# A change to a kernel

A Trainium2 kernel in raw Bass. Each change is traced through the code before it is run; then its result is given, and at the end why.

## The inputs

From the reference program:

~~~python
kernel_name = 'mk_macaron_d1_jaxref_r8_5e2197'
~~~

The reference program's inputs, by name, type and shape:

~~~text
L0_attn_x: float32 [2, 512, 256]
L0_attn_wq: float32 [2048, 256]
L0_attn_wk: float32 [512, 256]
L0_attn_wv: float32 [512, 256]
L0_attn_wo: float32 [256, 2048]
L0_ffn_gate_w: float32 [32, 256]
L0_ffn_Wg: float32 [32, 256, 96]
L0_ffn_Wu: float32 [32, 256, 96]
L0_ffn_Wd: float32 [32, 96, 256]
L0_ffn_cWg: float32 [16, 256, 128]
L0_ffn_cWu: float32 [16, 256, 128]
L0_ffn_cWd: float32 [16, 128, 256]
~~~

## The kernel

This version passes the check below. Parts that the changes do not touch are left out, as marked.

~~~python
import numpy as np
import concourse.bass as bass
from concourse import mybir
from contextlib import ExitStack
P = 128
B, S, D = 2, 512, 256
T = B * S
TT = T // P
SB = S // P
KD = D // P
H, HKV, DH = 16, 4, 128
GROUPS = H // HKV
E, TOP_K, MI = 32, 4, 96
NCH, CI = 16, 128
SMALL_SCALE = 0.05
EPS = 1e-5
PAIRS = TT * TOP_K
SLOT_TILES = PAIRS + E - 1
MIN_TILES = T * TOP_K // P
GROUP = 2
QW = SLOT_TILES + 1
LOAD = 4
XG, YB, ZB = 4, 4, 6
LAG = 8
RELOAD = 12
WI = MI + CI
EXP_COLS = KD * 2 * MI
CH_COLS = KD * 2 * CI + D
def macaron_kernel(nc, x_in, gate, w_exp, w_ch, w_down, wq, wk, wv, wo, decay, cos, sin, ident, tri, iotas, iota16, scan_keep, out):
    f32, f16, i32, u32 = mybir.dt.float32, mybir.dt.float16, mybir.dt.int32, mybir.dt.uint32
    f32r = mybir.dt.float32r
    ALU = mybir.AluOpType
    ACT = mybir.ActivationFunctionType
    AX = mybir.AxisListType
    ctx = ExitStack()
    with ctx:
        def sb(name, shape, dt=f32):
            return ctx.enter_context(nc.sbuf_tensor(name, shape, dt))
        def sem(name):
            return ctx.enter_context(nc.semaphore(name))
        def sems(name, n):
            return [sem(f"{name}{i}") for i in range(n)]
        xn_dram = [nc.dram_tensor(f"xn_dram{l}", (T, D), f32).ap() for l in range(2)]
        z_dram = [nc.dram_tensor(f"z_dram{l}", ((T * TOP_K + SLOT_TILES * P), D), f32).ap() for l in range(2)]
        w_ch_sb = sb("w_ch_sb", [P, NCH * CH_COLS])
        w_down_sb = sb("w_down_sb", [MI, E * D])
        gate_sb = sb("gate_sb", [P, KD, E])
# ... lines 48 to 50 left out
        ident_sb = sb("ident_sb", [P, P])
# ... lines 52 to 59 left out
        iota16_sb = sb("iota16_sb", [P, P], f16)
# ... lines 61 to 85 left out
        slot_ri = sb("slot_ri", [P, TT * TOP_K], i32)
        slot_q = sb("slot_q", [P, TT * TOP_K])
        slot_r = sb("slot_r", [P, TT * TOP_K])
# ... lines 89 to 120 left out
        with nc.sbuf_tensor("w_exp_sb", [P, E * EXP_COLS], f32) as w_exp_sb:
# ... lines 122 to 146 left out
        z_sb = [room.rearrange("p (k d) -> p k d", d=D) for room in z_rooms]
        hot_r = rope[:, :, :].rearrange("p a s -> p (a s)").bitcast(f16).rearrange("p (n r) -> p n r", r=P)
        hot_q = v_all[:, :].bitcast(f16).rearrange("p (n q) -> p n q", q=QW)
        slot_pick = oT_all[:, :].rearrange("p (t k e) -> p t k e", t=TT, k=TOP_K)
        dest_hot = kqT[:, 0, 0:TOP_K * QW].rearrange("p (k q) -> p k q", q=QW)
        bank = [ctx.enter_context(nc.psum_tensor(f"bank{i}", [P, 512], f32)) for i in range(8)]
        xT_ps = [bank[0], bank[1]]
        logit_ps = [bank[2 + i % 6] for i in range(TT)]
        rank_ps, tot_ps, ids_ps, tile_ps = bank[3], bank[4], bank[5], bank[6]
        h_ps, aT_ps, y_ps = [bank[2], bank[3]], [bank[4], bank[5]], [bank[6], bank[7]]
        o_ps, sc_ps = bank[1], [bank[2], bank[3]]
        res_ps = [bank[4 + i // 2][:, (i % 2) * D:(i % 2 + 1) * D] for i in range(TT)]
        const_in = sem("const_in")
        x_loaded = sems("x_loaded", TT)
        w_in = sems("w_in", NCH)
        dve_step = sem("dve_step")
        rvar_ready, rstd_ready = sem("rvar_ready"), sem("rstd_ready")
        xn_ready, xnT_mm, xnT_copied = sem("xn_ready"), sem("xnT_mm"), sem("xnT_copied")
        xn_stored = sems("xn_stored", 2)
        logits_mm = sem("logits_mm")
        top_ready, index_ready, rel_ready, exp_ready = sem("top_ready"), sem("index_ready"), sem("rel_ready"), sem("exp_ready")
        member_ready, rank_mm = sem("member_ready"), sem("rank_mm")
        used_ready = sem("used_ready")
        hot_ready, tile_e_ready, tile_e_mm = sem("hot_ready"), sem("tile_e_ready"), sem("tile_e_mm")
        ids_mm, ids_ready, tiles_ready, dest_ready = sem("ids_mm"), sem("ids_ready"), sem("tiles_ready"), sem("dest_ready")
        w_split_hi, w_split, xnT_split, o_split = sem("w_split_hi"), sem("w_split"), sem("xnT_split"), sem("o_split")
        w_reloaded = sem("w_reloaded")
        w_ready = sem("w_ready")
        xg_used = sems("xg_used", XG)
        xg_ready = [sems(f"xg_ready{l}_", XG) for l in range(2)]
        y_scattered = [sems(f"y_scattered{l}_", YB) for l in range(2)]
        results_stored = sem("results_stored")
        xgT_ready = sems("xgT_ready", 2)
        h_mm, silu_ready, act_ready = sems("h_mm", 2), sems("silu_ready", 2), sems("act_ready", 2)
        actT_mm, actT_ready = sems("actT_mm", 2), sems("actT_ready", 2)
        y_mm, y_copied = sems("y_mm", 2), sem("y_copied")
        z_in, z_scaled, x_part = sems("z_in", ZB), sem("z_scaled"), sem("x_part")
        x_done = sem("x_done")
        out_stored = sem("out_stored")
        kv_in, wq_in, wo_in, decay_in = sem("kv_in"), sems("wq_in", 2), sems("wo_in", 2), sems("decay_in", 2)
        v_copied = sem("v_copied")
        proj_mm, rope_read, roped = sem("proj_mm"), sem("rope_read"), sem("roped")
        scores_mm, masked = sem("scores_mm"), sems("masked", 2)
        pv_mm, o_copied, wo_mm = sem("pv_mm"), sem("o_copied"), sem("wo_mm")
        x2_copied = sem("x2_copied")
        N_CONST = 6
        def slot_of(l, t, buffers=2):
            n = l * SLOT_TILES + t
            return n % buffers, n // buffers
        def uses(l, t, s, buffers):
            return (l * SLOT_TILES + t - s + buffers - 1) // buffers
        def skip(eng, l, t, rings):
            for ring in rings:
                for s, signal in enumerate(ring):
                    eng.wait_ge(signal, uses(l, t, s, len(ring)))
                    left = uses(l + 1, 0, s, len(ring)) - uses(l, t, s, len(ring))
                    if left:
                        eng.sem_inc(signal, left)
        def tiles_used(eng, l):
            eng.wait_ge(used_ready, l + 1)
            return eng.value_load(n_used[0:1, 0:1], min_val=MIN_TILES, max_val=SLOT_TILES)
        def grouped(eng, used, tiles, drain, t=MIN_TILES):
            if t >= SLOT_TILES:
                drain(SLOT_TILES)
                return
            end = min(t + GROUP, SLOT_TILES)
            with eng.If(used > t):
                tiles(t, end)
                grouped(eng, used, tiles, drain, end)
            with eng.Else():
                drain(t)
        UNITS, GU = H * B, GROUPS * B
        def projections(n, place):
            g, m = n // GU, n % GU
            if n < 0:
                return [("q", 0, 0), ("k", 0, 0), ("v", 0, 0), ("k", 0, 1), ("v", 0, 1)]
            if place == "scores":
                return [("q", n + 1, (n + 1) % B)] if n + 1 < UNITS else []
            if g + 1 < HKV and 2 <= m < 6:
                return [("v" if m < 4 else "k", g + 1, m % 2)]
            return []
        def splits(n):
            if n < 0:
                return [("q", 0), ("k", 0)]
            found = [("o", n // 2)] if n % 2 == 0 else [("q", (n + 3) // 2)] if n + 3 < UNITS else []
            if n == 0:
                found.append(("q", 1))
            if n % GU == 3 and n // GU + 1 < HKV:
                found.append(("k", n // GU + 1))
            return found
        def split_buffer(key):
            kind, n = key
            return (kind, 0 if kind == "k" else n % 2)
        split_order = [key for n in range(-1, UNITS) for key in splits(n)]
        order = projections(-1, None)
        for n in range(UNITS):
            order += projections(n, "scores") + projections(n, "behind")
        rotated = [p for p in order if p[0] != "v"]
        copied = [p for p in order if p[0] == "v"]
        proj_bank = [bank[a] for a in (2, 3, 6, 1, 0)] + [bank[0]] * (len(order) - 5)
        block = ctx.enter_context(nc.Block())
        def load_results(sp, l, between=None):
            sp.wait_ge(results_stored, l + 1)
            for i in range(TT):
                n = l * TT + i
                if between and i == ZB:
                    between()
                if n >= ZB:
                    sp.wait_ge(x_done, n - ZB + 1)
                sp.dma_start(z_sb[n % ZB], z_dram[l][i * P * TOP_K:(i + 1) * P * TOP_K, :]
                             .rearrange("(p k) d -> p k d", k=TOP_K)).then_inc(z_in[n % ZB], 16)
        @block.sync
        def _(sp):
            for i in range(TT):
                sp.dma_start(x_sb[:, i, :], x_in[i * P:(i + 1) * P, :]).then_inc(x_loaded[i], 16)
                if i == 1:
                    sp.dma_start(ident_sb[:], ident[:, :]).then_inc(const_in, 16)
                    sp.dma_start(gate_sb[:], gate[:, :, :]).then_inc(const_in, 16)
            sp.dma_start(tri_sb[:], tri[:, :, :]).then_inc(const_in, 16)
            sp.dma_start(iota16_sb[:], iota16[:, :]).then_inc(const_in, 16)
            sp.dma_start(iotas_sb[:], iotas[:, :]).then_inc(const_in, 16)
            sp.dma_start(scan_keep_sb[:], scan_keep[:, :]).then_inc(const_in, 16)
            for i in range(TT):
                for c in (2 * i, 2 * i + 1):
                    if c >= NCH - XG:
                        sp.wait_ge(xg_ready[0][c - (NCH - XG)], 16)
                    sp.dma_start(w_exp_sb[:, 2 * c * EXP_COLS:2 * (c + 1) * EXP_COLS], w_exp[c, :, :]).then_inc(w_in[c], 16)
                    sp.dma_start(w_ch_sb[:, c * CH_COLS:(c + 1) * CH_COLS], w_ch[c, :, :]).then_inc(w_in[c], 16)
                    sp.dma_start(w_down_sb[:, c * 2 * D:(c + 1) * 2 * D], w_down[c, :, :]).then_inc(w_in[c], 16)
            for c in range(NCH):
                sp.wait_ge(w_in[c], 48)
                sp.sem_inc(w_ready, 1)
            def load_kv(g):
                if g >= 1:
                    sp.wait_ge(proj_mm, max(order.index((kind, g - 1, 1)) for kind in "kv") + 1)
                sp.dma_start(wk_sb, wk[g, :, :]).then_inc(kv_in, 16)
                sp.dma_start(wv_sb, wv[g, :, :]).then_inc(kv_in, 16)
            def load_head(h):
                u = h % 2
                if h >= 2:
                    sp.wait_ge(proj_mm, order.index(("q", 2 * (h - 2) + 1, 1)) + 1)
                sp.dma_start(wq_sb[u], wq[h, :, :]).then_inc(wq_in[u], 16)
                if h >= 2:
                    sp.wait_ge(masked[1], 2 * 2 * (h - 1))
                sp.dma_start(decay_sb[u], decay[h, :, :]).then_inc(decay_in[u], 16)
                if h >= 2:
                    sp.wait_ge(wo_mm, 2 * (h - 1))
                sp.dma_start(wo_sb[u], wo[h, :, :]).then_inc(wo_in[u], 16)
            def first_loads():
                load_kv(0)
                load_head(0)
                sp.dma_start(cos_sb, cos[:, :]).then_inc(const_in, 16)
                sp.dma_start(sin_sb, sin[:, :]).then_inc(const_in, 16)
            load_results(sp, 0, first_loads)
            for h in range(1, H):
                load_head(h)
                if h % GROUPS == 1 and h // GROUPS + 1 < HKV:
                    load_kv(h // GROUPS + 1)
            sp.wait_ge(wo_mm, UNITS)
            for c in range(RELOAD):
                sp.dma_start(w_exp_sb[:, 2 * c * EXP_COLS:2 * (c + 1) * EXP_COLS], w_exp[c, :, :]).then_inc(w_reloaded, 16)
            load_results(sp, 1)
            for i in range(TT):
                sp.wait_ge(x_done, TT + i + 1)
                sp.dma_start(out[i * P:(i + 1) * P, :], x_sb[:, i, :]).then_inc(out_stored, 16)
            sp.wait_ge(out_stored, 16 * TT)
        def split_lo(pool, key):
            buffer = split_buffer(key)
            pool.wait_ge(w_split_hi, split_order.index(key) + 1)
            nc.gpsimd.tensor_tensor(w_lo[buffer], w_whole[buffer], w_hi[buffer].bitcast(f32),
                                    ALU.subtract).then_inc(w_split, 1)
        def moe_pool(pool, l):
            pool.wait_ge(xn_stored[l], 16 * TT)
            pool.wait_ge(ids_ready, l + 1)
            def gather(t):
                s, n = slot_of(l, t, XG)
                pool.wait_ge(xg_used[s], n)
                pool.indirect_dma_start(out=xg[s], out_offset=None, in_=xn_dram[l][:, :],
                                        in_offset=bass.IndirectOffsetOnAxis(ap=ids[:, t:t + 1], axis=0)
                                        ).then_inc(xg_ready[l][t % XG], 16)
            def scatter(t):
                s, n = slot_of(l, t, YB)
                if t == 0:
                    pool.wait_ge(dest_ready, l + 1)
                pool.wait_ge(y_copied, l * SLOT_TILES + t + 1)
                pool.indirect_dma_start(out=z_dram[l][:, :],
                                        out_offset=bass.IndirectOffsetOnAxis(ap=dest[:, t:t + 1], axis=0),
                                        in_=y_sb[s], in_offset=None).then_inc(y_scattered[l][t % YB], 16)
            def tiles(a, b):
                for t in range(a, b):
                    gather(t)
                    if t >= LAG:
                        scatter(t - LAG)
            def drain(t):
                for u in range(t - LAG, t):
                    scatter(u)
                for u in range(YB):
                    pool.wait_ge(y_scattered[l][u], 16 * uses(0, t, u, YB))
                pool.sem_inc(results_stored, 1)
            tiles(0, MIN_TILES)
            grouped(pool, tiles_used(pool, l), tiles, drain)
            lag = 0 if l else 5
            for i in range(TT + lag):
                n = l * TT + i
                if i < TT:
                    pool.wait_ge(z_scaled, n + 1)
                    nc.gpsimd.tensor_tensor(x_sb[:, i, :], x_sb[:, i, :], z_sb[n % ZB][:, TOP_K - 1, :], ALU.add).then_inc(x_part, 1)
                if l == 0 and i == TT - 1:
                    for key in splits(-1):
                        split_lo(pool, key)
                if l == 0 and i >= lag:
                    pool.wait_ge(xnT_copied, TT + i - lag + 1)
                    cols = slice((i - lag) * P, (i - lag + 1) * P)
                    nc.gpsimd.tensor_tensor(xnT_lo[:, :, cols], xnT[:, :, cols], xnT_hi[:, :, cols].bitcast(f32),
                                            ALU.subtract).then_inc(xnT_split, 1)
        @block.gpsimd
        def _(pool):
            moe_pool(pool, 0)
            def add_rotated(p):
                r = rotated.index(p)
                kind, n, b = p
                pool.wait_ge(rope_read, r + 1)
                if kind == "k":
                    if n >= 2:
                        pool.wait_ge(scores_mm, (n - 1) * GU * SB)
                    dst = kT[n % 2][b]
                else:
                    if n >= 2:
                        pool.wait_ge(scores_mm, (n - 1) * SB)
                    dst = qT[n % 2]
                nc.gpsimd.tensor_tensor(dst, rope_a[r % 2], rope_b[r % 2], ALU.add).then_inc(roped, 1)
            for n in range(-1, UNITS):
                for p in projections(n, "scores"):
                    if p in rotated:
                        add_rotated(p)
                if n >= 0:
                    for key in splits(n):
                        split_lo(pool, key)
                    for p in projections(n, "behind"):
                        if p in rotated:
                            add_rotated(p)
            moe_pool(pool, 1)
        def split_hi(act_e, key):
            kind, n = key
            if kind == "k":
                act_e.wait_ge(kv_in, (n + 1) * 32)
            else:
                act_e.wait_ge({"q": wq_in, "o": wo_in}[kind][n % 2], (n // 2 + 1) * 16)
            buffer = split_buffer(key)
            nc.scalar.activation(w_hi[buffer], w_whole[buffer], ACT.Copy).then_inc(w_split_hi, 1)
        def copy_values(act_e, p):
            _, g, b = p
            act_e.wait_ge(proj_mm, order.index(p) + 1)
            if g >= 2:
                act_e.wait_ge(pv_mm, (g - 1) * GU)
            nc.scalar.activation(v_sb[g % 2][:, b * SB:(b + 1) * SB, :],
                                 proj_bank[order.index(p)][:, :].rearrange("p (t d) -> p t d", t=SB), ACT.Copy).then_inc(v_copied, 1)
        def scale_results(act_e, l, i):
            n = l * TT + i
            act_e.wait_ge(z_in[n % ZB], 16 * (n // ZB + 1))
            z = z_sb[n % ZB][:, TOP_K - 1, :]
            nc.scalar.activation(z, z, ACT.Copy, scale=wgt[:, i, TOP_K - 1:TOP_K]).then_inc(z_scaled, 1)
        def norm_act(act_e, s):
            def transposed(i):
                n = s * TT + i
                if s != 1:
                    act_e.wait_ge(xn_ready, n + 1)
                    act_e.dma_start(xn_dram[s // 2][i * P:(i + 1) * P, :], xn_sb[:, i, :]).then_inc(xn_stored[s // 2], 16)
                act_e.wait_ge(xnT_mm, n + 1)
                rows = xT_ps[n % 2][:, 0:D].rearrange("p (k t) -> p k t", k=KD)
                ins = nc.scalar.activation(xnT[:, :, i * P:(i + 1) * P], rows, ACT.Copy)
                if s == 1:
                    ins = nc.scalar.activation(xnT_hi[:, :, i * P:(i + 1) * P], rows, ACT.Copy)
                ins.then_inc(xnT_copied, 1)
            if s >= 1:
                nc.scalar.activation(table_warm[:, s:s + 1], ones_e[:, s:s + 1], ACT.Sqrt)
            if s == 1:
                for i in range(3):
                    scale_results(act_e, 0, i)
            for i in range(TT):
                n = s * TT + i
                if s == 1 and i + 3 < TT:
                    scale_results(act_e, 0, i + 3)
                act_e.wait_ge(rvar_ready, n + 1)
                nc.scalar.activation(rstd[:, i:i + 1], rvar[:, i:i + 1], ACT.Sqrt).then_inc(rstd_ready, 1)
                if i >= 1:
                    transposed(i - 1)
                if s == 1 and i == TT - 2:
                    for key in splits(-1):
                        split_hi(act_e, key)
                if s == 1 and i == TT - 1:
                    copy_values(act_e, ("v", 0, 0))
            transposed(TT - 1)
        def moe_act(act_e, l):
            norm_act(act_e, 2 * l)
            act_e.wait_ge(rel_ready, l + 1)
            nc.scalar.activation(top_exp[:], top_rel[:], ACT.Exp).then_inc(exp_ready, 1)
            used = tiles_used(act_e, l)
            def silu(t):
                s, n = slot_of(l, t)
                act_e.wait_ge(h_mm[s], n + 1)
                act_e.wait_ge(act_ready[s], n)
                nc.scalar.activation(silu_g[s], h_ps[s][:, 0:WI], ACT.Silu).then_inc(silu_ready[s], 1)
            def results_out(t):
                s, n = slot_of(l, t)
                act_e.wait_ge(y_mm[s], n + 1)
                y, _ = slot_of(l, t, YB)
                if t >= YB:
                    act_e.wait_ge(y_scattered[l][t % YB], t // YB * 16)
                nc.scalar.activation(y_sb[y], y_ps[s][:, 0:D], ACT.Copy).then_inc(y_copied, 1)
            def tiles(a, b):
                for t in range(a, b):
                    silu(t)
                    if t >= 2:
                        results_out(t - 2)
            def drain(t):
                results_out(t - 2)
                results_out(t - 1)
                skip(act_e, l, t, [silu_ready, [y_copied]])
            tiles(0, MIN_TILES)
            grouped(act_e, used, tiles, drain)
        @block.scalar
        def _(act_e):
            moe_act(act_e, 0)
            norm_act(act_e, 1)
            copy_values(act_e, ("v", 0, 1))
            for n in range(UNITS):
                for key in splits(n):
                    split_hi(act_e, key)
                for p in projections(n, "behind"):
                    if p in copied:
                        copy_values(act_e, p)
                act_e.wait_ge(pv_mm, n + 1)
                if n >= 2:
                    act_e.wait_ge(wo_mm, n - 1)
                nc.scalar.activation(oT_hi[n % 2], o_ps[:, :], ACT.Copy).then_inc(o_copied, 1)
            for i in range(TT):
                act_e.wait_ge(wo_mm, UNITS - 1 if i < SB else UNITS)
                nc.scalar.activation(x_sb[:, i, :], res_ps[i], ACT.Copy).then_inc(x2_copied, 1)
            moe_act(act_e, 1)
            for i in range(TT):
                scale_results(act_e, 1, i)
        def norm_dve(dve, tick, s):
            done = {}
            def after(key):
                if key in done:
                    dve.wait_ge(dve_step, done[key])
            def add(i, k):
                if s == 1 and 0 <= i < TT:
                    after(("add", i, k - 1))
                    ins = combine(dve, 0, i, k)
                    if k < TOP_K - 2:
                        done["add", i, k] = tick(ins)
                    else:
                        ins.then_inc(x_done, 1)
# ... lines 502 to 510 left out
            def variance(i):
                if 0 <= i < TT:
                    after(("stats", i))
                    done["aggr", i] = tick(nc.vector.bn_aggr(mv[:, i, :], stats[:, i % 2, :]))
            def guarded(i):
                if 0 <= i < TT:
                    after(("aggr", i))
                    done["eps", i] = tick(nc.vector.tensor_scalar_add(var_eps[:, i:i + 1], mv[:, i, 1:2], EPS))
            def inverse(i):
                if 0 <= i < TT:
                    after(("eps", i))
                    nc.vector.reciprocal(rvar[:, i:i + 1], var_eps[:, i:i + 1]).then_inc(rvar_ready, 1)
# ... lines 523 to 541 left out
        def route_dve(dve, link, l):
            if l == 0:
                dve.wait_ge(const_in, 16 * N_CONST)
            for i in range(TT):
                lg = logit_ps[i][:, 0:E]
# ... lines 547 to 568 left out
            link(nc.vector.tensor_reduce(ntile[:], over, AX.X, ALU.add))
            link(nc.vector.tensor_tensor_scan(ntile_incl[:], ones_e[:], ntile[:], 0.0, ALU.mult, ALU.add))
            nc.vector.tensor_copy(n_used[:], ntile_incl[0:1, E - 1:E]).then_inc(used_ready, 1)
            link(nc.vector.tensor_tensor(ntile_excl[:], ntile_incl[:], ntile[:], ALU.subtract))
            link(nc.vector.scalar_tensor_tensor(slot_base[:], ntile_excl[:].unsqueeze(2).broadcast_to([P, E, TT]), float(P),
                                                tot_excl, ALU.mult, ALU.add))
            link(nc.vector.tensor_tensor(slot_te[:], rank_ps[:, 0:TT * E].rearrange("p (t e) -> p t e", t=TT),
                                         slot_base[:].rearrange("p e t -> p t e"), ALU.add))
            link(nc.vector.tensor_tensor(slot_pick, chosen, slot_te[:].unsqueeze(2).broadcast_to([P, TT, TOP_K, E]),
                                         ALU.mult))
            link(nc.vector.tensor_reduce(slotf[:], slot_pick.rearrange("p t k e -> p (t k) e"), AX.X, ALU.add))
            link(nc.vector.tensor_copy(slot_ix[:], slotf[:]))
            nc.vector.tensor_single_scalar(slot_qi[:], slot_ix[:], 7, ALU.arith_shift_right)
            link(nc.vector.tensor_single_scalar(slot_ri[:], slot_ix[:], P - 1, ALU.bitwise_and))
            nc.vector.tensor_copy(slot_q[:], slot_qi[:])
            link(nc.vector.tensor_copy(slot_r[:], slot_ri[:]))
            for n in [i * TOP_K + k for k in range(TOP_K) for i in range(TT)]:
                nc.vector.tensor_scalar(hot_r[:, n, :], iota16_sb[:], slot_r[:, n:n + 1], None, ALU.is_equal)
                nc.vector.tensor_scalar(hot_q[:, n, :], iota16_sb[:, 0:QW], slot_q[:, n:n + 1], tok1[:, n // TOP_K:n // TOP_K + 1],
                                        ALU.is_equal, ALU.mult).then_inc(hot_ready, 1)
            link(nc.vector.tensor_scalar(tile_ge[:], ntile_incl[0:QW, :], part[0:QW, :], None, ALU.is_le))
            nc.vector.tensor_reduce(tile_e[:], tile_ge[:], AX.X, ALU.add).then_inc(tile_e_ready, 1)
            ids4 = ids_ps[:, 0:TOP_K * QW].rearrange("p (k q) -> p k q", q=QW)
            dve.wait_ge(ids_mm, l + 1)
            link(nc.vector.tensor_reduce(ids_sum[:], ids4.rearrange("p k q -> p q k"), AX.X, ALU.add))
            nc.vector.tensor_scalar(ids[:], ids_sum[:], -1.0, 0.0, ALU.add, ALU.max).then_inc(ids_ready, 1)
            dve.wait_ge(tile_e_mm, l + 1)
            link(nc.vector.tensor_scalar(tile_ec[:, 0, :], tile_ps[0:1, 0:QW], float(E - 1), None, ALU.min))
            nc.vector.tensor_single_scalar(tile_ec[:, 1, :], tile_ec[:, 0, :], 1, ALU.arith_shift_right).then_inc(tiles_ready, 1)
            link(nc.vector.scalar_tensor_tensor(dest_hot, ids4, 0.0, iota_k.unsqueeze(2).broadcast_to([P, TOP_K, QW]),
                                                ALU.is_gt, ALU.mult))
            nc.vector.scalar_tensor_tensor(dest_empty[:], ids_sum[:], 0.0, dump, ALU.is_equal, ALU.mult)
# ... lines 601 to 608 left out
        def top_index(dve, l, i):
            dve.wait_ge(top_ready, l * TT + i + 1)
            ins = nc.vector.max_index(top_ix[:, i, :], top[:, i, :], logit_ps[i][:, 0:E])
            ins.then_inc(index_ready, 1)
            return ins
        def experts_dve(dve, l):
            def rows_in(t):
                g, gn = slot_of(l, t, XG)
                s, n = slot_of(l, t)
                dve.wait_ge(xg_used[g], gn + 1)
                dve.wait_ge(h_mm[s], n)
                nc.vector.tensor_copy(xgT[s], xT_ps[s][:, 0:D].rearrange("p (k t) -> p k t", k=KD)).then_inc(xgT_ready[s], 1)
            def hidden_in(t):
                s, n = slot_of(l, t)
                dve.wait_ge(actT_mm[s], n + 1)
                dve.wait_ge(y_mm[s], n)
                nc.vector.tensor_copy(actT[s][0:MI, 0, :], aT_ps[s][0:MI, 0:P])
                nc.vector.tensor_copy(actT[s][:, 1, :], aT_ps[s][:, P:2 * P]).then_inc(actT_ready[s], 1)
            def product(t):
                s, n = slot_of(l, t)
                dve.wait_ge(silu_ready[s], n + 1)
                dve.wait_ge(actT_mm[s], n)
                nc.vector.tensor_tensor(act[s][:, 0:MI], silu_g[s][:, 0:MI], h_ps[s][:, WI:WI + MI], ALU.mult)
                nc.vector.scalar_tensor_tensor(act[s][:, MI:WI], silu_g[s][:, MI:WI], SMALL_SCALE,
                                               h_ps[s][:, WI + MI:2 * WI], ALU.mult, ALU.mult).then_inc(act_ready[s], 1)
            def tiles(a, b):
                for t in range(a, b):
                    rows_in(t)
                    if t >= 1:
                        product(t - 1)
                        hidden_in(t - 1)
            def drain(t):
                product(t - 1)
                hidden_in(t - 1)
                skip(dve, l, t, [xgT_ready, actT_ready, act_ready])
# ... lines 644 to 646 left out
        def combine(dve, l, i, k):
            n = l * TT + i
            if k == 0:
                dve.wait_ge(x_part, n + 1)
            return nc.vector.scalar_tensor_tensor(x_sb[:, i, :], z_sb[n % ZB][:, k, :], wgt[:, i, k:k + 1], x_sb[:, i, :],
                                                  ALU.mult, ALU.add)
        def attention_dve(dve):
            dve.wait_ge(const_in, 16 * (N_CONST + 2))
            def rotate(p):
                if p[0] == "v":
                    return
                r = rotated.index(p)
                dve.wait_ge(proj_mm, order.index(p) + 1)
                if r >= 2:
                    dve.wait_ge(roped, r - 1)
                h = DH // 2
                ps = proj_bank[order.index(p)]
                nc.vector.tensor_tensor(rope_a[r % 2], ps[:, :], cos_sb, ALU.mult)
                nc.vector.tensor_tensor(rope_b[r % 2][0:h, :], ps[h:DH, :], sin_sb[h:DH, :], ALU.mult)
                nc.vector.tensor_tensor(rope_b[r % 2][h:DH, :], ps[0:h, :], sin_sb[0:h, :], ALU.mult).then_inc(rope_read, 1)
            def mask(n, j):
                h = n // 2
                if j == 0:
                    dve.wait_ge(pv_mm, n)
                    dve.wait_ge(decay_in[h % 2], (h // 2 + 1) * 16)
                dve.wait_ge(scores_mm, n * SB + j + 1)
                nc.vector.tensor_tensor(probs[j], sc_ps[j % 2][:, 0:S - j * P], decay_sb[h % 2][:, 0:S - j * P],
                                        ALU.mult).then_inc(masked[j % 2], 1)
            def split_output(n):
                dve.wait_ge(o_copied, n + 1)
                if n >= 2:
                    dve.wait_ge(wo_mm, n - 1)
                nc.vector.tensor_tensor(oT_lo[n % 2], o_ps[:, :], oT_hi[n % 2].bitcast(f32), ALU.subtract).then_inc(o_split, 1)
            for p in projections(-1, None):
                rotate(p)
            for n in range(UNITS):
                if n >= 1:
                    split_output(n - 1)
                mask(n, 0)
                mask(n, 1)
                for p in projections(n, "scores"):
                    rotate(p)
                mask(n, 2)
                mask(n, 3)
                for p in projections(n, "behind"):
                    rotate(p)
            split_output(UNITS - 1)
        @block.vector
        def _(dve):
            chain = [0]
            def tick(ins):
                chain[0] += 1
                ins.then_inc(dve_step, 1)
                return chain[0]
            def link(ins):
                dve.wait_ge(dve_step, tick(ins))
            link(nc.vector.memset(ones_e[:], 1.0))
            norm_dve(dve, tick, 0)
            route_dve(dve, link, 0)
            experts_dve(dve, 0)
            norm_dve(dve, tick, 1)
            attention_dve(dve)
            norm_dve(dve, tick, 2)
            route_dve(dve, link, 1)
            experts_dve(dve, 1)
            for i in range(0, TT, 2):
                last = {}
                for k in range(TOP_K - 1):
                    for j in (i, i + 1):
                        if k:
                            dve.wait_ge(dve_step, last[j])
                        ins = combine(dve, 1, j, k)
                        if k < TOP_K - 2:
                            last[j] = tick(ins)
                        else:
                            ins.then_inc(x_done, 1)
        def transpose_rows(pe, s, after=None):
            for i in range(TT):
                n = s * TT + i
                pe.wait_ge(xn_ready, n + 1)
                if n >= 2:
                    pe.wait_ge(xnT_copied, n - 1)
                for k in range(KD):
                    ins = nc.tensor.transpose(xT_ps[n % 2][:, k * P:(k + 1) * P], xn_sb[:, i, k * P:(k + 1) * P], ident_sb[:])
                ins.then_inc(xnT_mm, 1)
                if after and i >= 1:
                    after(i - 1)
            if after:
                after(TT - 1)
        def moe_pe(pe, l):
            def logits(i):
                pe.wait_ge(xnT_copied, 2 * l * TT + i + 1)
                if i >= 6:
                    pe.wait_ge(index_ready, l * TT + i - 6 + 1)
                for k in range(KD):
                    ins = nc.tensor.matmul(logit_ps[i][:, 0:E], xnT[:, k, i * P:(i + 1) * P], gate_sb[:, k, :],
                                           start=(k == 0), stop=(k == KD - 1))
                ins.then_inc(logits_mm, 1)
            transpose_rows(pe, 2 * l, logits)
            pe.wait_ge(member_ready, l + 1)
            mem = member[:].rearrange("p t e -> p (t e)")
            nc.tensor.matmul(rank_ps[:, 0:TT * E], tri_sb[:, 0, :], mem, start=True, stop=True)
            nc.tensor.matmul(tot_ps[:, 0:TT * E], tri_sb[:, 1, :], mem, start=True, stop=True).then_inc(rank_mm, 1)
            for order_n, (k, i) in enumerate((k, i) for k in range(TOP_K) for i in range(TT)):
                n = i * TOP_K + k
                pe.wait_ge(hot_ready, l * PAIRS + order_n + 1)
                ins = nc.tensor.matmul(ids_ps[:, k * QW:(k + 1) * QW], hot_r[:, n, :], hot_q[:, n, :],
                                       start=(i == 0), stop=(i == TT - 1))
            ins.then_inc(ids_mm, 1)
            pe.wait_ge(tile_e_ready, l + 1)
            nc.tensor.transpose(tile_ps[0:1, 0:QW], tile_e[:, 0:1], ident_sb[0:QW, 0:QW]).then_inc(tile_e_mm, 1)
            pe.wait_ge(tiles_ready, l + 1)
            pe.wait_ge(ids_ready, l + 1)
            def rows_T(t):
                g, gn = slot_of(l, t, XG)
                s, n = slot_of(l, t)
                pe.wait_ge(xg_ready[l][t % XG], (t // XG + 1) * 16)
                pe.wait_ge(xgT_ready[s], n)
                for k in range(KD):
                    ins = nc.tensor.transpose(xT_ps[s][:, k * P:(k + 1) * P], xg[g][:, k * P:(k + 1) * P], ident_sb[:])
                ins.then_inc(xg_used[g], 1)
            def up(t, e, c):
# ... lines 769 to 779 left out
            def act_T(t):
                s, n = slot_of(l, t)
                pe.wait_ge(act_ready[s], n + 1)
                pe.wait_ge(actT_ready[s], n)
                nc.tensor.transpose(aT_ps[s][0:MI, 0:P], act[s][:, 0:MI], ident_sb[:])
                nc.tensor.transpose(aT_ps[s][:, P:2 * P], act[s][:, MI:WI], ident_sb[:]).then_inc(actT_mm[s], 1)
            def down(t, e, c):
                s, n = slot_of(l, t)
# ... lines 788 to 814 left out
            def drain(t):
                down(t - 3, *held[t - 3])
                act_T(t - 1)
                down(t - 2, *held[t - 2])
                down(t - 1, *held[t - 1])
                skip(pe, l, t, [xg_used, h_mm, actT_mm, y_mm])
            used = tiles_used(pe, l)
            tiles(0, MIN_TILES)
            grouped(pe, used, tiles, drain)
        def attention_pe(pe):
            def project(p):
                kind, n, b = p
                at = order.index(p)
                if at >= 5 and order[at - 1] in copied:
                    pe.wait_ge(v_copied, copied.index(order[at - 1]) + 1)
                elif at >= 5:
                    pe.wait_ge(rope_read, rotated.index(order[at - 1]) + 1)
                else:
                    pe.wait_ge(xnT_copied, TT + (b + 1) * SB)
                if kind == "q":
                    key = ("q", n // B)
                elif kind == "k":
                    key = ("k", n)
                if kind == "v":
                    pe.wait_ge(kv_in, (n + 1) * 32)
                    for t in range(SB):
                        for k in range(KD):
                            i = b * SB + t
                            ins = nc.tensor.matmul(proj_bank[at][:, t * DH:(t + 1) * DH], xnT[:, k, i * P:(i + 1) * P], wv_sb[:, k, :],
                                                   start=(k == 0), stop=(k == KD - 1))
                else:
                    pe.wait_ge(w_split, split_order.index(key) + 1)
                    pe.wait_ge(xnT_split, (b + 1) * SB)
                    hi, lo = [w.rearrange("p (k n) -> p k n", k=KD)
                              for w in (w_hi[split_buffer(key)], w_lo[split_buffer(key)])]
                    for k in range(KD):
                        for w, x in ((hi, xnT_hi), (lo, xnT_hi), (hi, xnT_lo)):
                            ins = nc.tensor.matmul(proj_bank[at][:, :], w[:, k, :], x[:, k, b * S:(b + 1) * S],
                                                   start=(k == 0 and w is hi and x is xnT_hi), stop=(k == KD - 1 and x is xnT_lo))
                ins.then_inc(proj_mm, 1)
            def scores(n, j):
                g, b = n // GU, n % B
                if j == 0:
                    pe.wait_ge(roped, max(rotated.index(("q", n, b)), rotated.index(("k", g, b))) + 1)
                pe.wait_ge(masked[j % 2], 2 * n + j // 2)
                nc.tensor.matmul(sc_ps[j % 2][:, 0:S - j * P], kT[g % 2][b][:, j * P:(j + 1) * P], qT[n % 2][:, j * P:],
                                 start=True, stop=True).then_inc(scores_mm, 1)
            def products(n):
                g, b = n // GU, n % B
                pe.wait_ge(o_split, n)
                if n % GU == 0:
                    pe.wait_ge(v_copied, (g + 1) * B)
                for j in range(SB):
                    pe.wait_ge(masked[j % 2], 2 * n + j // 2 + 1)
                    ins = nc.tensor.matmul(o_ps[:, j * P:], v_sb[g % 2][:, b * SB + j, :], probs[j], start=(j == 0), stop=(j == SB - 1),
                                           skip_group_check=True)
                ins.then_inc(pv_mm, 1)
            def output(n):
                h = n // B
                key = ("o", h)
                pe.wait_ge(w_split, split_order.index(key) + 1)
                pe.wait_ge(o_split, n + 1)
                hi, lo = w_hi[split_buffer(key)], w_lo[split_buffer(key)]
                for t in range(SB):
                    cols = slice(t * P, (t + 1) * P)
                    for o, w in ((oT_hi, hi), (oT_lo, hi), (oT_hi, lo)):
                        ins = nc.tensor.matmul(res_ps[(n % B) * SB + t], o[n % 2][:, cols], w, start=False, stop=False,
                                               skip_group_check=True)
                ins.then_inc(wo_mm, 1)
            def residual(pair):
                i = 2 * pair
                pe.wait_ge(x_done, i + 2)
                nc.tensor.matmul(bank[4 + pair][:, :], ident_sb[:], x_sb[:, i:i + 2, :], start=True, stop=False, skip_group_check=True)
            def beside(i):
                if i == 1:
                    residual(0)
                if i == 3:
                    residual(1)
                if i == 6:
                    residual(3)
                if i == 7:
                    for p in order[0:3]:
                        project(p)
                    project(order[3])
                    project(order[4])
                    pe.wait_ge(v_copied, 1)
                    residual(2)
            transpose_rows(pe, 1, beside)
            for n in range(UNITS):
                scores(n, 0)
                scores(n, 1)
                for p in projections(n, "scores"):
                    project(p)
                scores(n, 2)
                scores(n, 3)
                if n >= 1:
                    output(n - 1)
                for p in projections(n, "behind"):
                    project(p)
                products(n)
            output(UNITS - 1)
        @block.tensor
        def _(pe):
            pe.wait_ge(const_in, 16 * N_CONST)
            moe_pe(pe, 0)
            attention_pe(pe)
            moe_pe(pe, 1)
def _constants():
    f = np.float32
    half = np.arange(0, DH, 2, dtype=f) / f(DH)
    inv_freq = (f(1.0) / np.power(f(10000.0), half)).astype(f)
    ang = np.arange(S, dtype=f)[:, None] * inv_freq[None, :]
    c, s = np.cos(ang).astype(f).T, np.sin(ang).astype(f).T
    cos = np.concatenate([c, c], 0)
    sin = np.concatenate([s, -s], 0)
    lam = np.exp2(-8.0 * np.arange(1, H + 1, dtype=f) / f(H)).astype(f)
    diff = np.arange(S, dtype=f)[None, :] - np.arange(P, dtype=f)[:, None]
    decay = np.where(diff[None] >= 0, np.exp(-lam[:, None, None] * np.maximum(diff, 0)[None]), 0.0).astype(f)
    ident = np.eye(P, dtype=f)
    tri = np.stack([np.triu(np.ones((P, P)), 1), np.ones((P, P))], 1).astype(np.float16)
    p = np.arange(P)[:, None]
    row = lambda a: np.tile(a, (P, 1))
# ... lines 937 to 939 left out
    keep = np.tile(np.tile(np.r_[0.0, np.ones(TT - 1)], E), (P, 1)).astype(f)
    return dict(decay=decay, cos=cos, sin=sin, ident=ident, tri=tri, iotas=iotas, iota16=iota16, scan_keep=keep)
def kernel(L0_attn_x, L0_attn_wq, L0_attn_wk, L0_attn_wv, L0_attn_wo, L0_ffn_gate_w, L0_ffn_Wg, L0_ffn_Wu, L0_ffn_Wd,
# ... lines 943 to 946 left out
    def contract_first(w, heads):
        w = np.asarray(w)
        return w.reshape(heads, -1, KD, P).transpose(0, 3, 2, 1).reshape(heads, P, -1)
# ... lines 950 to 955 left out
        gate=np.asarray(L0_ffn_gate_w).reshape(E, KD, P).transpose(2, 1, 0),
        w_exp=up, w_ch=np.concatenate([cup, cd], 2),
        w_down=wd.reshape(NCH, 2, MI, D).transpose(0, 2, 1, 3).reshape(NCH, MI, 2 * D),
# ... lines 959 to 963 left out
    for name, a in arrays.items():
        arrays[name] = a = np.ascontiguousarray(a)
        args[name] = nc.dram_tensor(name, a.shape, _mybir.dt.from_np(a.dtype), kind="ExternalInput").ap()
    args["out"] = nc.dram_tensor("out", (T, D), _mybir.dt.float32, kind="ExternalOutput").ap()
# ... lines 968 to 971 left out
~~~

## The check

Each version is built for the chip and then run in the instruction-level simulator with its race detector on. The run must end, and the outputs must be finite and agree with the reference within bounds. A version can fail by a data race, a semaphore race, a deadlock, NaN or inf, wrong values, a read of memory that it has not written, or a refusal by the build. The simulator fills memory that was never written with NaN and refuses most reads of bytes that still belong to an earlier tile.

## Change 1, to the kernel above

~~~diff
--- before.py
+++ after.py
@@ -156,7 +156,7 @@
         h_ps, aT_ps, y_ps = [bank[2], bank[3]], [bank[4], bank[5]], [bank[6], bank[7]]
         o_ps, sc_ps = bank[1], [bank[2], bank[3]]
         res_ps = [bank[4 + i // 2][:, (i % 2) * D:(i % 2 + 1) * D] for i in range(TT)]
-        const_in = sem("const_in")
+        gate_in, const_in = sem("gate_in"), sem("const_in")
         x_loaded = sems("x_loaded", TT)
         w_in = sems("w_in", NCH)
         dve_step = sem("dve_step")
@@ -167,6 +167,7 @@
         top_ready, index_ready, rel_ready, exp_ready = sem("top_ready"), sem("index_ready"), sem("rel_ready"), sem("exp_ready")
         member_ready, rank_mm = sem("member_ready"), sem("rank_mm")
         used_ready = sem("used_ready")
+        slot_r_ready, hot_r_ready = sem("slot_r_ready"), sem("hot_r_ready")
         hot_ready, tile_e_ready, tile_e_mm = sem("hot_ready"), sem("tile_e_ready"), sem("tile_e_mm")
         ids_mm, ids_ready, tiles_ready, dest_ready = sem("ids_mm"), sem("ids_ready"), sem("tiles_ready"), sem("dest_ready")
         w_split_hi, w_split, xnT_split, o_split = sem("w_split_hi"), sem("w_split"), sem("xnT_split"), sem("o_split")
@@ -189,7 +190,7 @@
         scores_mm, masked = sem("scores_mm"), sems("masked", 2)
         pv_mm, o_copied, wo_mm = sem("pv_mm"), sem("o_copied"), sem("wo_mm")
         x2_copied = sem("x2_copied")
-        N_CONST = 6
+        N_CONST = 4
         def slot_of(l, t, buffers=2):
             n = l * SLOT_TILES + t
             return n % buffers, n // buffers
@@ -219,7 +220,7 @@
         def projections(n, place):
             g, m = n // GU, n % GU
             if n < 0:
-                return [("q", 0, 0), ("k", 0, 0), ("v", 0, 0), ("k", 0, 1), ("v", 0, 1)]
+                return [("v", 0, 0), ("v", 0, 1), ("q", 0, 0), ("k", 0, 0), ("k", 0, 1)]
             if place == "scores":
                 return [("q", n + 1, (n + 1) % B)] if n + 1 < UNITS else []
             if g + 1 < HKV and 2 <= m < 6:
@@ -237,13 +238,15 @@
         def split_buffer(key):
             kind, n = key
             return (kind, 0 if kind == "k" else n % 2)
+        pairs = [i * TOP_K + k for k in range(TOP_K) for i in range(TT)]
+        pool_hot = pairs[1::2]
         split_order = [key for n in range(-1, UNITS) for key in splits(n)]
         order = projections(-1, None)
         for n in range(UNITS):
             order += projections(n, "scores") + projections(n, "behind")
         rotated = [p for p in order if p[0] != "v"]
         copied = [p for p in order if p[0] == "v"]
-        proj_bank = [bank[a] for a in (2, 3, 6, 1, 0)] + [bank[0]] * (len(order) - 5)
+        proj_bank = [bank[a] for a in (6, 0, 2, 3, 1)] + [bank[0]] * (len(order) - 5)
         block = ctx.enter_context(nc.Block())
         def load_results(sp, l, between=None):
             sp.wait_ge(results_stored, l + 1)
@@ -260,22 +263,28 @@
             for i in range(TT):
                 sp.dma_start(x_sb[:, i, :], x_in[i * P:(i + 1) * P, :]).then_inc(x_loaded[i], 16)
                 if i == 1:
-                    sp.dma_start(ident_sb[:], ident[:, :]).then_inc(const_in, 16)
-                    sp.dma_start(gate_sb[:], gate[:, :, :]).then_inc(const_in, 16)
+                    sp.dma_start(ident_sb[:], ident[:, :]).then_inc(gate_in, 16)
+                    sp.dma_start(gate_sb[:], gate[:, :, :]).then_inc(gate_in, 16)
             sp.dma_start(tri_sb[:], tri[:, :, :]).then_inc(const_in, 16)
             sp.dma_start(iota16_sb[:], iota16[:, :]).then_inc(const_in, 16)
             sp.dma_start(iotas_sb[:], iotas[:, :]).then_inc(const_in, 16)
             sp.dma_start(scan_keep_sb[:], scan_keep[:, :]).then_inc(const_in, 16)
-            for i in range(TT):
-                for c in (2 * i, 2 * i + 1):
-                    if c >= NCH - XG:
-                        sp.wait_ge(xg_ready[0][c - (NCH - XG)], 16)
-                    sp.dma_start(w_exp_sb[:, 2 * c * EXP_COLS:2 * (c + 1) * EXP_COLS], w_exp[c, :, :]).then_inc(w_in[c], 16)
-                    sp.dma_start(w_ch_sb[:, c * CH_COLS:(c + 1) * CH_COLS], w_ch[c, :, :]).then_inc(w_in[c], 16)
-                    sp.dma_start(w_down_sb[:, c * 2 * D:(c + 1) * 2 * D], w_down[c, :, :]).then_inc(w_in[c], 16)
-            for c in range(NCH):
+            def load_chunk(c):
+                sp.dma_start(w_exp_sb[:, 2 * c * EXP_COLS:2 * (c + 1) * EXP_COLS], w_exp[c, :, :]).then_inc(w_in[c], 16)
+                sp.dma_start(w_ch_sb[:, c * CH_COLS:(c + 1) * CH_COLS], w_ch[c, :, :]).then_inc(w_in[c], 16)
+                sp.dma_start(w_down_sb[:, c * 2 * D:(c + 1) * 2 * D], w_down[c, :, :]).then_inc(w_in[c], 16)
+            def count_chunk(c):
                 sp.wait_ge(w_in[c], 48)
                 sp.sem_inc(w_ready, 1)
+            for c in range(NCH - XG):
+                load_chunk(c)
+            for c in range(NCH - 2 * XG):
+                count_chunk(c)
+            for c in range(NCH - XG, NCH):
+                sp.wait_ge(xg_ready[0][c - (NCH - XG)], 16)
+                load_chunk(c)
+            for c in range(NCH - 2 * XG, NCH):
+                count_chunk(c)
             def load_kv(g):
                 if g >= 1:
                     sp.wait_ge(proj_mm, max(order.index((kind, g - 1, 1)) for kind in "kv") + 1)
@@ -315,7 +324,12 @@
             pool.wait_ge(w_split_hi, split_order.index(key) + 1)
             nc.gpsimd.tensor_tensor(w_lo[buffer], w_whole[buffer], w_hi[buffer].bitcast(f32),
                                     ALU.subtract).then_inc(w_split, 1)
+        def one_hot_r(eng, n):
+            return eng.tensor_scalar(hot_r[:, n, :], iota16_sb[:], slot_r[:, n:n + 1], None, ALU.is_equal)
         def moe_pool(pool, l):
+            pool.wait_ge(slot_r_ready, l + 1)
+            for n in pool_hot:
+                one_hot_r(nc.gpsimd, n).then_inc(hot_r_ready, 1)
             pool.wait_ge(xn_stored[l], 16 * TT)
             pool.wait_ge(ids_ready, l + 1)
             def gather(t):
@@ -429,14 +443,14 @@
                     scale_results(act_e, 0, i + 3)
                 act_e.wait_ge(rvar_ready, n + 1)
                 nc.scalar.activation(rstd[:, i:i + 1], rvar[:, i:i + 1], ACT.Sqrt).then_inc(rstd_ready, 1)
-                if i >= 1:
-                    transposed(i - 1)
-                if s == 1 and i == TT - 2:
+                lag = 2 if s == 1 else 1
+                if i >= lag:
+                    transposed(i - lag)
+                if s == 1 and i == TT - 3:
                     for key in splits(-1):
                         split_hi(act_e, key)
-                if s == 1 and i == TT - 1:
-                    copy_values(act_e, ("v", 0, 0))
-            transposed(TT - 1)
+            for i in range(TT - lag, TT):
+                transposed(i)
         def moe_act(act_e, l):
             norm_act(act_e, 2 * l)
             act_e.wait_ge(rel_ready, l + 1)
@@ -469,6 +483,7 @@
         def _(act_e):
             moe_act(act_e, 0)
             norm_act(act_e, 1)
+            copy_values(act_e, ("v", 0, 0))
             copy_values(act_e, ("v", 0, 1))
             for n in range(UNITS):
                 for key in splits(n):
@@ -581,9 +596,11 @@
             nc.vector.tensor_single_scalar(slot_qi[:], slot_ix[:], 7, ALU.arith_shift_right)
             link(nc.vector.tensor_single_scalar(slot_ri[:], slot_ix[:], P - 1, ALU.bitwise_and))
             nc.vector.tensor_copy(slot_q[:], slot_qi[:])
-            link(nc.vector.tensor_copy(slot_r[:], slot_ri[:]))
-            for n in [i * TOP_K + k for k in range(TOP_K) for i in range(TT)]:
-                nc.vector.tensor_scalar(hot_r[:, n, :], iota16_sb[:], slot_r[:, n:n + 1], None, ALU.is_equal)
+            nc.vector.tensor_copy(slot_r[:], slot_ri[:]).then_inc(slot_r_ready, 1)
+            dve.wait_ge(slot_r_ready, l + 1)
+            for n in pairs:
+                if n not in pool_hot:
+                    one_hot_r(nc.vector, n)
                 nc.vector.tensor_scalar(hot_q[:, n, :], iota16_sb[:, 0:QW], slot_q[:, n:n + 1], tok1[:, n // TOP_K:n // TOP_K + 1],
                                         ALU.is_equal, ALU.mult).then_inc(hot_ready, 1)
             link(nc.vector.tensor_scalar(tile_ge[:], ntile_incl[0:QW, :], part[0:QW, :], None, ALU.is_le))
@@ -677,13 +694,15 @@
                 if n >= 2:
                     dve.wait_ge(wo_mm, n - 1)
                 nc.vector.tensor_tensor(oT_lo[n % 2], o_ps[:, :], oT_hi[n % 2].bitcast(f32), ALU.subtract).then_inc(o_split, 1)
-            for p in projections(-1, None):
-                rotate(p)
+            rotate(("q", 0, 0))
+            rotate(("k", 0, 0))
             for n in range(UNITS):
                 if n >= 1:
                     split_output(n - 1)
                 mask(n, 0)
                 mask(n, 1)
+                if n == 0:
+                    rotate(("k", 0, 1))
                 for p in projections(n, "scores"):
                     rotate(p)
                 mask(n, 2)
@@ -744,12 +763,15 @@
                 ins.then_inc(logits_mm, 1)
             transpose_rows(pe, 2 * l, logits)
             pe.wait_ge(member_ready, l + 1)
+            pe.wait_ge(const_in, 16 * N_CONST)
             mem = member[:].rearrange("p t e -> p (t e)")
             nc.tensor.matmul(rank_ps[:, 0:TT * E], tri_sb[:, 0, :], mem, start=True, stop=True)
             nc.tensor.matmul(tot_ps[:, 0:TT * E], tri_sb[:, 1, :], mem, start=True, stop=True).then_inc(rank_mm, 1)
             for order_n, (k, i) in enumerate((k, i) for k in range(TOP_K) for i in range(TT)):
                 n = i * TOP_K + k
                 pe.wait_ge(hot_ready, l * PAIRS + order_n + 1)
+                if n in pool_hot:
+                    pe.wait_ge(hot_r_ready, l * len(pool_hot) + pool_hot.index(n) + 1)
                 ins = nc.tensor.matmul(ids_ps[:, k * QW:(k + 1) * QW], hot_r[:, n, :], hot_q[:, n, :],
                                        start=(i == 0), stop=(i == TT - 1))
             ins.then_inc(ids_mm, 1)
@@ -825,7 +847,9 @@
             def project(p):
                 kind, n, b = p
                 at = order.index(p)
-                if at >= 5 and order[at - 1] in copied:
+                if at == 5:
+                    pe.wait_ge(v_copied, 2)
+                elif at >= 5 and order[at - 1] in copied:
                     pe.wait_ge(v_copied, copied.index(order[at - 1]) + 1)
                 elif at >= 5:
                     pe.wait_ge(rope_read, rotated.index(order[at - 1]) + 1)
@@ -862,6 +886,8 @@
             def products(n):
                 g, b = n // GU, n % B
                 pe.wait_ge(o_split, n)
+                if n == 0:
+                    pe.wait_ge(rope_read, rotated.index(("k", 0, 1)) + 1)
                 if n % GU == 0:
                     pe.wait_ge(v_copied, (g + 1) * B)
                 for j in range(SB):
@@ -886,17 +912,16 @@
                 pe.wait_ge(x_done, i + 2)
                 nc.tensor.matmul(bank[4 + pair][:, :], ident_sb[:], x_sb[:, i:i + 2, :], start=True, stop=False, skip_group_check=True)
             def beside(i):
-                if i == 1:
+                if i == 2:
                     residual(0)
-                if i == 3:
+                if i == 4:
                     residual(1)
                 if i == 6:
+                    project(order[0])
+                if i == 7:
+                    for p in order[1:5]:
+                        project(p)
                     residual(3)
-                if i == 7:
-                    for p in order[0:3]:
-                        project(p)
-                    project(order[3])
-                    project(order[4])
                     pe.wait_ge(v_copied, 1)
                     residual(2)
             transpose_rows(pe, 1, beside)
@@ -915,7 +940,7 @@
             output(UNITS - 1)
         @block.tensor
         def _(pe):
-            pe.wait_ge(const_in, 16 * N_CONST)
+            pe.wait_ge(gate_in, 32)
             moe_pe(pe, 0)
             attention_pe(pe)
             moe_pe(pe, 1)
~~~

### Trace

**Step 1. Hunks.**
- `const_in` splits: ident and gate go to `gate_in`, and `N_CONST` becomes 4.
- New semaphores are `slot_r_ready` and `hot_r_ready`.
- The opening projection order becomes v00, v01, q00, k00, k01 in banks 6, 0, 2, 3, 1.
- `pairs` and `pool_hot` are added.
- SP issues chunks 0..11, counts 0..7, loads 12..15 behind `xg_ready`, then counts 8..15.
- Pool writes half of `hot_r`.
- `norm_act` uses lag 2 at s == 1, `split_hi` moves to i == 5, and `copy_values` v00 moves after the norm.
- DVE drops one link and skips the Pool rows; `rotate` of k01 moves behind mask(0,1).
- PE gains waits on `const_in`, `hot_r_ready`, `v_copied` 2 and `rope_read`. The `beside` places move, and the first wait is on `gate_in`.

**Step 2. Constants.** `gate_in` receives 2 × 16 = 32, and PE waits 32 before any transpose or logits matmul. `const_in` receives 64 from tri, iota16, iotas and scan_keep. The cos and sin loads, issued only after `results_stored`, bring it to 96. `route_dve` waits 16·4 = 64. Could a partial cos or sin increment meet that 64? They are issued only behind layer 0's stored results, so no. `attention_dve` waits 16·6 = 96, which is the full total. PE reads `tri_sb` after `const_in` 64. Printed readers of ident and gate are PE only.

**Step 3. SP chunks.** `w_in[c]` gets 48 from three DMAs, and `w_ready` still rises in chunk order 0..15. Can SP block for ever on `xg_ready[0][0..3]` at 16? Gathers 0..3 wait for `xg_used[s]` ≥ 0, `ids_ready` and `xn_stored`, none of which needs a weight. Gather 4 waits for `xg_used[0]` ≥ 1, which PE raises only after `xg_ready` 16, so the first 16 belongs to one DMA. No cycle appears. The PE waits on `w_ready` are in left-out lines; the counts of chunks 0..7 now come no later than before.

**Step 4. Pool one-hots.** `pairs` has 32 entries and `pool_hot` takes 16 of them: n = 4, 12, 20, 28, 1, and so on. PE walks (k, i) in the same order. Its first Pool item is order_n 1, n = 4, with wait l·16+1; the last is n = 31 with wait l·16+16. Each wait matches the increments.
- Operands: `iota16_sb` (f16 SBUF), `slot_r` (fp32 [P,1] scalar), `hot_r` (f16 SBUF). No PSUM is touched, so GpSimd may reach all of them.
- `iota16_sb` is loaded before DVE passes `const_in` 64, and DVE then raises `slot_r_ready`. That orders Pool behind the DMA.
- Is `slot_r` overwritten at l = 1 under a Pool read? Pool increments `hot_r_ready`, PE waits on it before `ids_mm`, and DVE waits for `ids_mm`. Closed.
- `hot_r` aliases `rope`. At l = 1 the last rope reads are Pool's `add_rotated`, whose `roped` PE waits for before its scores. The chain then runs through `wo_mm`, ACT's `x2_copied` and the norm to `slot_r_ready` 2, apart from the left-out reader of `x2_copied`. Pool's own reads also act on the same partitions per core as its later writes; the old rope bytes and the new `hot_r` bytes never cross cores.

**Step 5. Dropped link.** `slot_r` now increments `slot_r_ready`, and `dve.wait_ge(slot_r_ready, l + 1)` follows. The `slot_q` copy sits ahead of it on DVE, whose queue the Trainium skill's PSUM page calls strict FIFO, so that wait also covers `slot_q`. `tick` numbers come from `chain`, so they shift consistently. `hot_ready` still follows DVE's own `hot_r` write through the later `hot_q` instruction.

**Step 6. ACT lag in norm 1.** Does lag 2 close a cycle with Pool? Pool at i = 6 waits for tile 1 copied (TT+2) before giving `x_part` 8. ACT copies tile 1 in iteration 3. `scale_results(7)`, which Pool i = 7 needs anyway, starts iteration 4, so no new dependency arises. Likewise tile 0 is copied in iteration 2, and `scale_results(6)` is in iteration 3. PE transpose i needs copy i−2; transposes 0 and 1 need none from this norm. The tail copies tiles 6 and 7. At s = 0 and 2 the lag is 1, as before.

`split_hi` at i = 5 waits for `kv_in` 32 and `wq_in` 16. SP issues those in `first_loads` before z tile 6, whose scaling precedes ACT iteration 4. Pool's `split_lo` at i = 7 needs only these. The placement of `w_hi` is left out and not judged.

**Step 7. PE opening.** `beside(6)` runs after transpose 7: v00 waits for `xnT_copied` 12 and writes bank 6. `beside(7)`: v01 waits 16, so every xT read of bank 0 has ended. Then q00 goes to bank 2, k00 to bank 3 and k01 to bank 1, with `xnT_split` 4, 4 and 8.
- Bank 6 against `residual(2)`: `v_copied` ≥ 1 precedes it.
- `residual(0)` and `residual(1)` write banks 4 and 5 after `x_done` 2 and 4; `residual(3)` writes bank 7 after 8.
- ACT's v00 copy waits for `proj_mm` 1 and v01 for 2. ACT reaches them after transposed(7), and PE has no wait on `v_copied` before these projections. No cycle.

**Step 8. First unit.** `rotated` begins q00, k00, k01, q11. DVE rotates in that order, and Pool adds in that order.
- scores(0,0) waits for `roped` 2, hence banks 2 and 3 have been read.
- Project q11 is at = 5 in bank 0, where v01 was; `pe.wait_ge(v_copied, 2)` closes it. At = 6 follows q11 and uses its `rope_read`, 4.
- DVE does mask(0,0), mask(0,1), k01, q11. The `roped` waits for r = 2 and 3 are 1 and 2, both already due.
- PE scores(0,2) waits for `masked[0]` 1, with no need of k01.
- Does products(0) overwrite bank 1 before k01 is read? `pe.wait_ge(rope_read, rotated.index(("k", 0, 1)) + 1)` waits for 3. Closed.
- scores(1,0) waits for `roped` 4, covering k01 and q11.
- A middle trip, n = 8: v for group 1 was copied, and `v_copied` 4 is waited for. That path is untouched.
- `load_kv(1)` waits for `proj_mm` 5, covering k01 at index 4 and v01 at index 1.
- The last unit, n = 31, adds no projection.

**Step 9. Semaphores.** The printed set is roughly 130 with three more, below the 256 the Trainium skill's overview gives.

**Step 10. Weighing.** No fault was met. The riskiest new access is PE's write of `o_ps` in bank 1 while k01 may still be unread there, closed by the `rope_read` 3 wait in `products`. Next comes Pool's write over `rope`, closed by `slot_r_ready`. The forecast is a pass, with some doubt left for the unseen buffer placement.

Verdict before the run: it passes the check (chance of passing: 87 in 100).

### Result

The version passed the check.

## Why change 1 passed

A near version failed with a data race:

~~~text
PsumBankConflict: PSUM bank conflict (core 0): PE WRITE(bank1) and the earlier DVE READ(bank1) both use PSUM bank 1, partitions 0-31, and nothing orders them: the earlier instruction is DVE instruction #437 and engine PE is only synchronized with DVE instructions through #434.
Prior Instruction I-6077 : DVE TensorTensor out=[dt.float32@rope_set+132096:[[2048, 64], [1, 512]]] in=[dt.float32@bank1_set:[[512, 64], [1, 512]], dt.float32@rot_set+512:[[1024, 64], [1, 512]]] op=AluOpType.mult  update:S[rope_read]++1
[cut]
~~~

From that version to this one:

~~~diff
--- before.py
+++ after.py
@@ -887,4 +887,6 @@
                 g, b = n // GU, n % B
                 pe.wait_ge(o_split, n)
+                if n == 0:
+                    pe.wait_ge(rope_read, rotated.index(("k", 0, 1)) + 1)
                 if n % GU == 0:
                     pe.wait_ge(v_copied, (g + 1) * B)
~~~

The riskiest spot is PSUM bank 1. The new `proj_bank` list `(6, 0, 2, 3, 1)` puts `("k", 0, 1)` in bank 1, and `o_ps` is `bank[1]` too. The change also moves that projection's `rotate` behind `mask(0, 0)` and `mask(0, 1)` on DVE. Before `products(0)` writes, PE has waited for no more of DVE's mask work than `masked[0]` 1 and `masked[1]` 1 (the latter in `scores(0, 3)`), which `mask(0, 0)` and `mask(0, 1)` give, so its first matmul could write bank 1 while DVE has yet to read the k projection. `o_split` is waited for at 0 there, and `v_copied` at 2 says nothing of DVE's read of the k projection.

The added `pe.wait_ge(rope_read, rotated.index(("k", 0, 1)) + 1)` waits for 3, the increment on the last of the three DVE reads of bank 1. The near version lacks just these two lines. Its message names the PE write and a DVE TensorTensor that reads `bank1_set` and updates `rope_read`; PE was synchronized through DVE #434 only, while the read is #437.

The rule comes from the message and from the Trainium skill's PSUM page: two engines must not use one bank and quadrant at once, and the chip raises an error instead of stalling. The wait in `project(q11)`, which PE passes before `products(0)`, does not help: it is for `v_copied` 2, not for `rope_read`.

The trace in hindsight. The forecast was right. Step 8 decided it: it asks whether `products(0)` overwrites bank 1 before k01 is read and closes with the wait for 3, the line the near version lacks.

Step 9's "roughly 130" semaphores is too high: the printed declarations give 118, and 121 with the three new ones, still below 256. Step 4 says "The last is n = 31 with wait l·16+16", which recounts correctly. Its list "n = 4, 12, 20, 28, 1" does not: `pairs[1::2]` takes the odd i for each k, so the entry after 28 is 5, and n = 1 stays with DVE. The code uses `pool_hot.index(n)`, so the waits match all the same.

Steps 3, 4 and 6 rest partly on left-out lines: the `w_ready` waits, the readers of `x2_copied` and the placement of `w_hi`. The pass settles, for the simulator, the doubts about SP blocking on `xg_ready`, the Pool one-hots over `rope`, and the ACT lag of 2. It settles nothing about the chip.

To carry over. When a projection's read of its PSUM bank is moved later, check that the bank's next writer waits for a semaphore count that covers that read, here `rope_read` before the `o_ps` matmuls.
